# A change to a kernel

A Trainium2 kernel in raw Bass. Each change is traced through the code before it is run; then its result is given, and at the end why.

## The inputs

The reference program's inputs, by name, type and shape:

~~~text
x: float32 [8, 256, 512]
ctx_2048: float32 [8, 256, 512]
L0_xattn_Wq: float32 [512, 512]
L0_xattn_Wk: float32 [128, 512]
L0_xattn_Wv: float32 [128, 512]
L0_xattn_Wfc: float32 [512, 512]
L0_xattn_bfc: float32 [512]
L0_ffn_gate_weight: float32 [8, 512]
L0_ffn_gate_w: float32 [8, 352, 512]
L0_ffn_up_w: float32 [8, 352, 512]
L0_ffn_down_w: float32 [8, 512, 352]
L0_ffn_sh_gate_w: float32 [704, 512]
L0_ffn_sh_up_w: float32 [704, 512]
L0_ffn_sh_down_w: float32 [512, 704]
~~~

## The kernel

This version passes the check below. Parts that the changes do not touch are left out, as marked.

~~~python
from contextlib import ExitStack
import concourse.bass as bass
from concourse import mybir
F32 = mybir.dt.float32
BF16 = mybir.dt.bfloat16
I32 = mybir.dt.int32
F16 = mybir.dt.float16
ALU = mybir.AluOpType
ACT = mybir.ActivationFunctionType
AX = mybir.AxisListType
P = 128
D = 512
KD = D // P
BATCH, SEQ = 8, 256
T = BATCH * SEQ
TILES = T // P
HEADS, GROUPS, HD = 32, 8, 16
HPG = HEADS // GROUPS
SCALE = HD ** -0.5
# ... lines 20 to 33 left out
BLOCKS, BT = 4, 512
TPB = BT // P
KQ = 1 + KD
PARTS_Q = (0, 0, 1)
PARTS_K = (0, 1, 0)
STACK = len(PARTS_Q) * HD
ROWS = STACK + 2
SIDES, SIDE = 2, P // 2
MG, HH, UB = 2, 2, BT // SEQ
UG = MG * UB
UNITS = BLOCKS * KD
NM = 2 * SIDES * MG * HH * UB
# ... lines 46 to 52 left out
FREE = 16
# ... lines 54 to 58 left out
def build(nc, x, ctxT, wqT, wkvT, wfcT, bfc, gwT, wgu, wdn, out):
    def dram(name, shape, dt=F32):
        return nc.dram_tensor(name, shape, dt, kind="Internal").ap()
    q_parts = dram("q_parts", (2, KD, BLOCKS, P, BT), F16)
    k_parts = dram("k_parts", (2, BLOCKS, P, BT), F16)
    o_parts = dram("o_parts", (BLOCKS, KD, P, BT))
    o_sums = dram("o_sums", (BLOCKS, KD, MG * HPG, BT))
    o_recs = dram("o_recs", (BLOCKS, KD, MG * HPG, BT))
# ... lines 67 to 77 left out
    with ExitStack() as ctx:
# ... lines 79 to 93 left out
        def dn_place(e, part):
            at = 2 * (DN0 + e * DN_W if e < NE else SHDN0 + (e - NE) * DN_W) + part * DN_W
# ... lines 96 to 100 left out
        q_words, k_words, v_words, p_words = MG * HH * BT // 2, MG * BT // 2, TPB * GROUPS * VW, 2 * HPG * SEQ
        P3_0 = SHGU0 - (KD * D + 4 * D + D)
        at = 0
        q_st = [words(at + s * q_words, q_words).bitcast(F16).rearrange("p (g h t) -> p g h t", g=MG, h=HH) for s in range(4)]
        at += 4 * q_words
        probs = [words(at + s * p_words, p_words).rearrange("p (k n) -> p k n", k=2) for s in range(2)]
        at += 2 * p_words
        v_res = [words(at + n * v_words, v_words).rearrange("p (a g c) -> p a g c", a=TPB, g=GROUPS) for n in range(BLOCKS)]
        at += BLOCKS * v_words
        P1_0 = at
        assert at <= GU0 + HELD * GU_W
        at = DN0 + (NE - HELD) * DN_W
        KV_0 = at
        k_st = [words(at + s * k_words, k_words).bitcast(F16).rearrange("p (g t) -> p g t", g=MG) for s in range(4)]
        at += 4 * k_words
        assert at <= P3_0
        x_in = [words(at + s * TPB * D, TPB * D).rearrange("p (a d) -> p a d", a=TPB) for s in range(3)]
        at += 3 * TPB * D
        xnT = [words(at + s * KD * BT, KD * BT).bitcast(F16).rearrange("p (s k t) -> p s k t", s=2, k=KD) for s in range(2)]
        at += 2 * KD * BT
        cxT = [words(at + s * KD * BT, KD * BT).rearrange("p (k t) -> p k t", k=KD) for s in range(2)]
        at += 2 * KD * BT
        assert at <= SHGU0 + SH * (GU_W + DN_W)
        at = P1_0
        wq_sb = words(at, KD * D).rearrange("p (k n) -> p k n", k=KD)
        at += KD * D
        wkv_sb = words(at, KD * 2 * P).rearrange("p (k n) -> p k n", k=KD)
        at += KD * 2 * P
        wq_words = words(at, KD * D)
        wq16 = wq_words.bitcast(F16).rearrange("p (s k n) -> p s k n", s=2, k=KD)
        at += KD * D
        parts = [words(at + s * BT, BT).bitcast(F16).rearrange("p (s t) -> p s t", s=2) for s in range(3)]
        at += 3 * BT
        max_stage = [words(at + s * HALF, HALF) for s in range(4)]
        at += 4 * HALF
        assert at <= KV_0
        assert P1_0 + HALF <= GU0 + HELD * GU_W
        stage_p2 = [words(P1_0, HALF), words(P3_0 + KD * D, HALF)]
        stage_p3 = [words(KV_0 + s * HALF, HALF) for s in range(2)] + [words(DN0 + DN_W, HALF)]
        assert KV_0 + 2 * HALF <= P3_0
        assert KV_0 + 4 * k_words + 2 * D <= P3_0
        V_LAST = P1_0 - v_words
        assert V_LAST >= GU0 + (HELD - 1) * GU_W and P1_0 + 2 * D <= GU0 + HELD * GU_W and v_words == 2 * D
# ... lines 144 to 150 stand in the diff
        oT = [words(at + s * D, D).rearrange("p (k t) -> p k t", k=KD) for s in range(TPB)]
        oT_rows = [words(at + s * D, D) for s in range(TPB)]
        at += TPB * D
        bfc_sb = words(at, D)
        at += D
        assert at == SHGU0
        rows = sb("rows", [P, 8 * D])
        def row(i):
            return rows[:, i * D:(i + 1) * D]
        ident = sb("ident", [P, P])
        tri = sb("tri", [P, P])
        ones = sb("ones", [P, P])
        lower = sb("lower", [P, NE // 2, NE // 2])
        iota_f = sb("iota_f", [P, SLOTS + 1])
        gw_sb = sb("gw_sb", [P, KD, NE])
        zero_row = sb("zero_row", [P, D])
        ln16_sb = sb("ln16_sb", [P, D])
        dn_tail = sb("dn_tail", [P, D])
        dn_max = sb("dn_max", [P, NE + SH])
        dn_max_all = sb("dn_max_all", [NE + SH, 1])
        dn_exp = sb("dn_exp", [P, NE + SH], I32)
        dn_scale_i = sb("dn_scale_i", [P, NE + SH], I32)
        dn_inv_i = sb("dn_inv_i", [P, NE + SH], I32)
        dn_scale, dn_inv = dn_scale_i[:].bitcast(F32), dn_inv_i[:].bitcast(F32)
        h_sum = sb("h_sum", [P, 2])
        h_scale_i = sb("h_scale_i", [P, 2], I32)
        h_scale = h_scale_i[:].bitcast(F32)
        h_root = sb("h_root", [P, 2])
        half_max = sb("half_max", [P, CUTS])
        w_max = sb("w_max", [P, NE + SH])
        w_max_all = sb("w_max_all", [NE + SH, 1])
        w_exp = sb("w_exp", [P, NE + SH], I32)
        w_scale_i = sb("w_scale_i", [P, NE + SH], I32)
        w_inv_i = sb("w_inv_i", [P, NE + SH], I32)
        w_scale, w_inv = w_scale_i[:].bitcast(F32), w_inv_i[:].bitcast(F32)
        inv_slot = sb("inv_slot", [P, SLOTS + 1, 2])
        inv_now = sb("inv_now", [P, 2, 2])
# ... lines 188 to 195 left out
        o_st = [rows[:, 2 * D * s:2 * D * (s + 1)].rearrange("p (g t) -> p g t", g=MG) for s in range(2)]
# ... lines 197 to 247 left out
        sum_sb = tile_cmp[:, P:2 * P]
# ... lines 249 to 286 left out
        st_ld = [sem(f"st_ld{s}") for s in range(4)]
        kones, v_ones = sem("kones"), sem("v_ones")
        max_ready, max_done, mxt_ready = sem("max_ready"), sem("max_done"), sem("mxt_ready")
        nm_first, nm_done, rec_done = sem("nm_first"), sem("nm_done"), sem("rec_done")
        nm_in = [sem(f"nm_in{s}") for s in range(4)]
        st_ready, exp_done, pv_ready, pv_evac = sem("st_ready"), sem("exp_done"), sem("pv_ready"), sem("pv_evac")
        sum_ld, rec_st, chunk_ld, chunk_st = sem("sum_ld"), sem("rec_st"), sem("chunk_ld"), sem("chunk_st")
        chunk_done, CHUNK_SEEN = wq_low, KD
        O_ST = 16 * (HPG + 1)
        attn_st = [sem(f"attn_st{s}") for s in range(2)]
# ... lines 297 to 345 left out
        def _(sp):
# ... lines 347 to 351 left out
                    for k in range(KD):
                        sp.dma_start(wkv_sb[:, k, :], wkvT[:, k, :]).then_inc(c_first[k], 16)
                        sp.dma_start(cxT[s][:, k, :], ctxT[n, :, k, :]).then_inc(c_first[k], 16)
                else:
                    sp.dma_start(cxT[s], ctxT[n]).then_inc(c_ld[s], 16)
            def load_x_block(n):
                if n >= 3:
                    sp.wait_ge(xT_ready, TPB * (n - 2))
                sp.dma_start(x_in[n % 3], x_blocks[n]).then_inc(x_ld[n % 3], 16)
            def load_half(h):
                if h >= 4:
                    sp.wait_ge(half_max_done, h - 3)
                sp.dma_start(max_stage[h % 4], wgu[h // 2, :, h % 2 * HALF:(h % 2 + 1) * HALF]).then_inc(max_ld[h % 4], 16)
            load_ctx(0)
            for s in range(2):
                sp.dma_start(wq_sb[:, 2 * s:2 * s + 2, :], wqT[:, 2 * s:2 * s + 2, :]).then_inc(wq_ld[s], 16)
            sp.wait_ge(c_first[KD - 1], 32)
            load_x_block(1)
            load_ctx(1)
            for h in range(2):
                load_half(h)
            load_x_block(2)
            for h in range(2, 4):
                load_half(h)
            def store_parts(n, l):
                sp.wait_ge(rest_done, KQ + KQ * n + l + 1)
                dst = k_parts[:, n] if l == 0 else q_parts[:, l - 1, n]
                par = (KQ * n + l) % 3
                sp.dma_start(dst.rearrange("s p t -> p s t"), parts[par]).then_inc(parts_st[par], 16)
            def load_ring(i):
                if i >= 3:
                    sp.wait_ge(dn_max_done, i - 2)
                sp.dma_start(dn_raw(i % 3), wdn[i]).then_inc(ring_ld[i % 3], 16)
            def load_down(e):
                if e < NE - 1:
                    sp.dma_start(dn_raw(e + 1), wdn[e]).then_inc(dn_ld_late if e in (5, 6) else dn_ld, 16)
                else:
# ... lines 389 to 405 stand in the diff
                    load_ctx(n + 2)
                if n == 1:
                    load_x_block(3)
                for l in range(KQ):
                    store_parts(n, l)
                    if KQ * n + l + 4 < CUTS:
                        load_half(KQ * n + l + 4)
                    if (n, l) in first_units:
                        if n == 1:
                            for b in range(3):
                                sp.wait_ge(parts_st[b], FREE + 16 * len(range(b, KQ, 3)))
                            sp.wait_ge(kones, 2 * 4)
                        load_unit(0, first_units[n, l])
            for b in range(3):
                sp.wait_ge(parts_st[b], FREE + 16 * len(range(b, BLOCKS * KQ, 3)))
            sp.wait_ge(kq_ready, KQ * BLOCKS)
            def nm_rows(v):
                sp.wait_ge(nm_done, v + 1)
                for part in range(2):
                    sp.dma_start(q_st[v % 4][STACK + part:STACK + part + SIDE + 1:SIDE].rearrange("a g h t -> a (g h t)"),
                                 nm[v % 2][:, part, :]).then_inc(nm_in[v % 4], 16)
            def store_attn(u):
                sp.wait_ge(pv_evac, MG * (u + 1))
                n, m, st = u // KD, u % KD, o_st[u % 2]
                sp.dma_start(o_sums[n, m].rearrange("(g c) t -> c g t", c=HPG),
                             st[HD:HD + VW * (HPG - 1) + 1:VW]).then_inc(attn_st[u % 2], 16)
                for c in range(HPG):
                    sp.dma_start(o_parts[n, m].rearrange("(g c d) t -> c d g t", g=MG, c=HPG)[c],
                                 st[VW * c:VW * c + HD]).then_inc(attn_st[u % 2], 16)
            nm_rows(1)
# ... lines 436 to 446 stand in the diff
                sp.wait_ge(chunk_st, 16 * KD * (t // TPB + 1))
                sp.dma_start(oT_rows[t % TPB], attnT_dram[t].rearrange("p k t -> p (k t)")).then_inc(a_ld[t % TPB], 16)
            def load_res_rows(b, s):
                sp.dma_start(res_in[s], xb_dram[bass.ds(b * 2 + s, 1)].rearrange("o p d -> (o p) d")).then_inc(r_ld[s], 16)
            for u in range(12, 16):
                if u + 2 < UNITS:
                    nm_rows(u + 2)
                for i in {12: (0, 1, 2), 13: (3, 4), 14: (6, 7, 8)}.get(u, ()):
                    load_ring(i)
                if u == 15:
                    sp.wait_ge(attn_st[0], FREE + O_ST * UNITS // 2)
                    for s in range(2):
                        sp.wait_ge(xb_st[s], 16 * TILES // 2)
                    for s in range(2):
# ... lines 461 to 473 stand in the diff
                sp.wait_ge(ln16_done, t + 1)
                sp.dma_start(tile_of(xnT_dram, t), ln16[s]).then_inc(lnt_stored[s], 16)
            def store_x2(t, s):
                sp.wait_ge(x2_done, t + 1)
                sp.dma_start(tile_of(x2_dram, t), x2_sb[s]).then_inc(x2_stored[s], 16)
            def store_xn2(t, s):
                sp.wait_ge(ln2_done, t + 1)
                sp.dma_start(tile_of(xn2_dram, t), xn2_sb[s]).then_inc(xn2_stored[s], 16)
            for t in range(TILES - 2):
                if t + TPB < TILES:
                    load_attn(t + TPB)
# ... lines 485 to 490 stand in the diff
                store_lnT(t - 2, t % 2)
                store_x2(t, t % 2)
                sp.wait_ge(fc_ready, t - 1)
                sp.wait_ge(lnt_stored[t % 2], FREE + 16)
                sp.dma_start(first_xT[t % 2], xnT_dram[t % 2]).then_inc(sx_ld[t % 2], 16)
                store_xn2(t, t % 2)
            def h_rows(w):
                s = w % 2
                sp.wait_ge(h_cut, w + 1)
                if w >= 2:
                    sp.wait_ge(dn_done, w - 1)
                sp.dma_start(hT[s][:].rearrange("p a j t -> p (a j) t"), h_sb[s][:].bitcast(F16),
                             transpose=True).then_inc(hT_ld[s], 16)
            store_lnT(TILES - 2, 0)
            h_rows(0)
            store_lnT(TILES - 1, 1)
            for s in range(2):
                sp.wait_ge(lnt_stored[s], FREE + 16 * TILES // 2)
                sp.wait_ge(x2_stored[s], FREE + 16 * TILES // 2)
                sp.wait_ge(xn2_stored[s], FREE + 16 * TILES // 2)
            def load_shared(t, s):
                sp.dma_start(xT[s], tile_of(xnT_dram, t)).then_inc(sx_ld[s], 16)
            def load_res_x2(t, s):
                sp.dma_start(tok_in[s], tile_of(x2_dram, t)).then_inc(x2_ld[s], 16)
            def store_base(t, s):
                sp.wait_ge(y_evac, 2 * t + 2)
                sp.dma_start(tile_of(x2_dram, t), tok_in[s]).then_inc(base_st[s], 16)
            for t in range(2):
                load_shared(t + 2, t)
            for w in range(B0):
                t, c = w // 2, w % 2
                if c == 1 and 2 <= t < EARLY - 2:
                    sp.wait_ge(u_ready, w + 1)
                    load_shared(t + 2, t % 2)
                if w >= 4 and c == 0:
                    store_base(t - 2, t % 2)
# ... lines 527 to 576 left out
            def store_pair(m, side):
                store_out(m + side * EARLY, late_done(m) if side else early_done(m), 2 * m + side)
            def load_pair(m, side):
                if m < EARLY:
                    load_res(m + side * EARLY, 2 * m + side)
            for w in range(C0, TOTAL):
# ... lines 583 to 601 left out
                if m == 0:
                    store_slots(w - B0 - 2, w % 2)
                    if c == 1:
                        for first in range(2):
                            for side in range(2):
                                load_pair(first, side)
# ... lines 608 to 614 left out
        def _(pool):
# ... lines 616 to 633 left out
            for n in range(BLOCKS):
                nc.gpsimd.memset(v_res[n], 0.0).then_inc(v_ones, 1)
                pool.wait_ge(v_ones, 2 * n + 1)
                nc.gpsimd.memset(v_res[n][:, :, :, HD:HD + 1], 1.0).then_inc(v_ones, 1)
            pool.wait_ge(v_ones, 2 * BLOCKS)
            pool.wait_ge(ln_done, 2 * TPB)
            for s in range(4):
                for side in range(SIDES):
                    nc.gpsimd.memset(k_st[s][SIDE * side + SIDE // 2:SIDE * (side + 1)], ONE).then_inc(kones, 1)
            pool.wait_ge(kones, 4 * SIDES)
# ... lines 644 to 653 left out
                nc.gpsimd.dma_start(stage_p3[h % 3], wgu[h // 2, :, h % 2 * HALF:(h % 2 + 1) * HALF]).then_inc(gu_ld[h % 3], 16)
            def scaled_weights(c):
                return stage_p2[c % 2] if c < CUTS_P2 else stage_p3[(c - CUTS_P2) % 3], w_scale[:, cut_order[c] // 2:cut_order[c] // 2 + 1]
            def scale_weights(c):
                stage, scale = scaled_weights(c)
                pool.wait_ge(gu_first, c + 1)
                nc.gpsimd.tensor_tensor(stage, stage, scale.broadcast_to([P, HALF]), ALU.mult).then_inc(gu_scaled, 1)
            def pool_cuts(c):
                return c + 1 if c < CUTS_P2 else CUTS_P2 + (c - CUTS_P2) // 2 + 1
            def second_part(c):
                stage, _ = scaled_weights(c)
                high, low = cut_place(cut_order[c])
                pool.wait_ge(gu_scaled, pool_cuts(c))
                nc.gpsimd.tensor_tensor(low, stage, high, ALU.subtract).then_inc(gu_cut, 1)
                pool.wait_ge(gu_cut, pool_cuts(c))
            def cut_weights(c):
                stage, scale = scaled_weights(c)
                high, _ = cut_place(cut_order[c])
                pool.wait_ge(gu_ld[c % 2], 16 * (c // 2 + 1))
                nc.gpsimd.tensor_tensor(high, stage, scale.broadcast_to([P, HALF]), ALU.mult).then_inc(gu_first, 1)
                scale_weights(c)
                second_part(c)
                if c + 2 < CUTS_P2:
                    load_cut(c + 2)
            pool.wait_ge(kq_ready, KQ * BLOCKS)
            pool.wait_ge(scale_done, 1)
            for b in range(3):
                pool.wait_ge(parts_st[b], FREE + 16 * len(range(b, BLOCKS * KQ, 3)))
            for c in range(2):
                load_cut(c)
            def load_x(t):
                if t >= 2:
                    pool.wait_ge(xb_st[t % 2], t // 2 * 16)
                nc.gpsimd.dma_start(xb_sb[t % 2], x_tiles[t]).then_inc(xb_ld[t % 2], 16)
            def add_bias(t):
                pool.wait_ge(xb_ld[t % 2], t // 2 * 16 + 16)
# ... lines 690 to 707 stand in the diff
            def scale_chunk(i, loaded):
                n, m, s = i // KD, i % KD, chunk_set(i)
                pool.wait_ge(chunk_ld, 32 * loaded)
                nc.gpsimd.tensor_tensor(chunk_raw[s], chunk_raw[s], chunk_rec[s], ALU.mult).then_inc(chunk_done, 1)
                pool.wait_ge(chunk_done, CHUNK_SEEN + i + 1)
                nc.gpsimd.dma_start(attnT_dram[n * TPB:(n + 1) * TPB, :, m, :].rearrange("a p t -> p a t"),
                                    chunk_raw[s].rearrange("p (a t) -> p a t", a=TPB)).then_inc(chunk_st, 16)
            pool.wait_ge(w_fc, 48)
            load_x(0)
# ... lines 717 to 738 stand in the diff
                for j, raw in enumerate(pieces):
                    scaled = nc.gpsimd.tensor_tensor(raw, raw, dn_scale[:, e:e + 1].broadcast_to([P, n]), ALU.mult)
                scaled.then_inc(dn_scaled, 1)
                pool.wait_ge(dn_scaled, count)
                for j, raw in enumerate(pieces):
                    part = nc.gpsimd.tensor_tensor(dn_place(e, 1)[:, j * n:(j + 1) * n], raw,
# ... lines 745 to 755 stand in the diff
                if h == 0:
                    for i in range(last, last + 2):
                        load_chunk(i)
                if h % 2 == 0:
                    scale_weights(c)
                    second_part(c)
                else:
                    pool.wait_ge(gu_cut_v, h // 2 + 1)
                if h == 1:
                    for i in range(last, last + 2):
                        scale_chunk(i, last + 2)
                    for i in range(last + 2, last + 4):
                        load_chunk(i)
                if h == 3:
                    for i in range(last + 2, last + 4):
                        scale_chunk(i, last + 4)
                if h + 3 < 2 * HELD:
                    load_held(h + 3)
            for c in range(SH):
                dn_second(NE + c, c + 1, [dn_raw((NE + c) % 3)])
            pool.wait_ge(pre_ready, 1)
            nc.gpsimd.iota(lane_iota, [[1, P]], base=0, channel_multiplier=0,
                           allow_small_or_imprecise_dtypes=True).then_inc(iotas, 1)
            nc.gpsimd.iota(tok_id, [[P, TILES]], base=0, channel_multiplier=1,
                           allow_small_or_imprecise_dtypes=True).then_inc(iotas, 1)
            def gather_slot(m):
                if m >= 2:
                    pool.wait_ge(xt_ready, m - 1)
                nc.gpsimd.indirect_dma_start(
                    out=slot_in[m % 2], out_offset=None, in_=xn2_rows,
                    in_offset=bass.IndirectOffsetOnAxis(ap=slot_tok[:, m:m + 1], axis=0)).then_inc(slot_ld[m % 2], 16)
            pool.wait_ge(toks_done, 1)
            for s in range(2):
                pool.wait_ge(xn2_stored[s], FREE + 16 * TILES // 2)
            for m in range(SLOTS):
                gather_slot(m)
            for s in range(2):
                pool.wait_ge(y_st[s], FREE + 16 * ((SLOTS + 1 - s) // 2))
            for q in range(2 * EARLY):
# ... lines 795 to 799 left out
                for to, idx in ((gather_1[q], p1_i), (gather_2[q], p2_i)):
                    nc.gpsimd.indirect_dma_start(
                        out=to, out_offset=None, in_=slot_y,
                        in_offset=bass.IndirectOffsetOnAxis(ap=idx[:, t:t + 1], axis=0)).then_inc(gat_ld[q % 4], 16)
        @block.scalar
        def _(act):
            act.dma_start(x_in[0], x_blocks[0]).then_inc(x_ld[0], 16)
            for stored in parts_st + lnt_stored:
                act.sem_inc(stored, FREE)
            act.wait_ge(consts, 2)
            def cut_first(n, l):
# ... lines 811 to 814 left out
                act.wait_ge(parts_st[par], FREE + 16 * uses)
# ... lines 816 to 824 left out
            def neg_max_rows(v, s, par):
                act.wait_ge(nm_done, v + 1)
                for part in range(2):
                    act.dma_start(q_st[s][STACK + part:STACK + part + SIDE + 1:SIDE].rearrange("a g h t -> a (g h t)"),
                                  nm[par][:, part, :]).then_inc(nm_in[s], 16)
# ... lines 830 to 838 left out
            def v_out(n):
                act.wait_ge(v_ready, n + 1)
                act.wait_ge(v_ones, 2 * n + 2)
                nc.scalar.copy(v_res[n][:, :, :, 0:HD],
# ... lines 843 to 882 left out
            def attn_out(p):
                u, g = p // MG, p % MG
                act.wait_ge(pv_ready, UB * (p + 1))
                act.wait_ge(attn_st[u % 2], FREE + O_ST * (u // 2))
                nc.scalar.copy(o_st[u % 2][:, g, :], bank[6]).then_inc(pv_evac, 1)
            for G in range(UNITS * UG):
                n = G // (UG * KD)
# ... lines 890 to 898 left out
            attn_out(UNITS * MG - 1)
            def lnt_out(t, s, stored):
                act.wait_ge(lnt_ready, t + 1)
                act.wait_ge(lnt_stored[s], stored * 16 + FREE)
                nc.scalar.activation(ln16[s][:, 0:D], bank[4 + s][:], ACT.Copy, scale=X_SCALE)
                nc.scalar.copy(lnT[s], bank[4 + s][:]).then_inc(lnt_evac, 1)
            def gate_out(t, s):
                act.wait_ge(gate_ready, t + 1)
                nc.scalar.copy(logits[:, bass.ds(t, 1), :], bank[6 + s][:, 0:NE].unsqueeze(1)).then_inc(gate_evac, 1)
# ... lines 908 to 914 left out
            def dn_first(e, pieces):
                for j, raw in enumerate(pieces):
                    n = DN_W // len(pieces)
                    part = nc.scalar.activation(dn_place(e, 0)[:, j * n:(j + 1) * n], raw, ACT.Copy, scale=dn_scale[:, e:e + 1])
                part.then_inc(dn_high, 1)
            def first_part(h):
                if h >= 2 * (HELD - 1):
                    act.wait_ge(chunk_st, 16 * UNITS)
# ... lines 923 to 1011 left out
        def _(pe):
# ... lines 1013 to 1025 left out
                if a == TPB - 1:
                    mm.then_inc(v_ready, 1)
            def project_q(n, m, between=None):
                if n > 0:
                    pe.wait_ge(rest_done, n * KQ + Q_BANKS[n][m] + 1)
                else:
                    pe.wait_ge(wq_low, m + 1)
                if n == BLOCKS - 1 and m == KD - 1:
                    pe.wait_ge(rest_done, (n + 1) * KQ + 2)
                if n == BLOCKS - 1 and Q_BANKS[n][m] == 3:
                    pe.wait_ge(nm_done, 1)
                if Q_BANKS[n][m] == 4:
                    pe.wait_ge(kq_read, n + 2)
                for k in range(KD):
                    for i, (xp, wp) in enumerate(((0, 0), (0, 1), (1, 0))):
                        mm = nc.tensor.matmul(bank[Q_BANKS[n][m]], wq16[:, wp, k, m * P:(m + 1) * P], xnT[n % 2][:, xp, k, :],
                                              start=(k == 0 and i == 0), stop=(k == KD - 1 and i == 2))
                    if k == KD - 1:
                        mm.then_inc(kq_ready, 1)
                    if between is not None and k % 2 == 1:
                        between(k // 2)
            def top_transpose(c, at):
                nc.tensor.transpose(at[0:1, 0:P], kq_max[:, c:c + 1], ident[:]).then_inc(kq_t, 1)
            def top_back(i, at):
                pe.wait_ge(kq_row_done, i + 1)
                nc.tensor.transpose(at[:, P:P + 1], kq_row[i % 2], ident[0:1, 0:1]).then_inc(kq_tt, 1)
            def max_fill(v, s, j, qt, banks=(0, 2)):
                two = banks[0] != banks[1]
                if not (isinstance(v, int) and v == 0 and j == 0 and qt == 0):
                    pe.wait_ge(max_done, v * (2 * UG) + (2 * j + qt - (1 if two else 0)))
                g, b = j // UB, j % UB
                for side in reversed(range(SIDES)):
                    for h in range(HH):
                        lo, hi = SIDE * side, SIDE * side + STACK
                        mm = nc.tensor.matmul(bank[banks[qt] + side][:, h * SEQ:(h + 1) * SEQ],
                                              q_st[s][lo:hi, g, h, b * SEQ + qt * P:b * SEQ + (qt + 1) * P],
                                              k_st[s][lo:hi, g, b * SEQ:(b + 1) * SEQ], start=True, stop=True,
# ... lines 1063 to 1069 stand in the diff
            def x_transpose(n, a):
                if n < 2:
                    pe.wait_ge(ln_done, n * TPB + a + 1)
                else:
                    pe.wait_ge(ln_pool, (n - 2) * TPB + a + 1)
                if n > 0 and a >= 2:
                    pe.wait_ge(rest_done, n * KQ + a)
                for k in range(KD):
                    tr = nc.tensor.transpose(bank[XT_BANKS[a]][:, k * P:(k + 1) * P],
                                             x_in[n % 3][:, a, k * P:(k + 1) * P], ident[:])
                tr.then_inc(xT_ready, 1)
            for n in range(BLOCKS):
                last = n == BLOCKS - 1
                project_k(n)
                if n == 0:
                    for a in range(TPB):
                        x_transpose(0, a)
                    project_v(0, 0)
                    project_v(0, 1)
                    pe.wait_ge(consts, 2)
                    pe.wait_ge(wq_square, 1)
                    top_transpose(WQ, bank[3])
                    project_v(0, 2)
                    top_back(0, bank[3])
                    pe.wait_ge(kq_max_done, 1)
                    top_transpose(0, bank[4])
                    project_v(0, 3)
                else:
                    if last:
                        pe.wait_ge(rest_done, n * KQ + 4)
                        max_transpose(0, 0, to=3)
                    for a in range(TPB):
                        x_transpose(n, a)
                    pe.wait_ge(v_free, n + 1)
                    project_v(n, 0)
                    project_v(n, 1)
                    pe.wait_ge(rest_done, n * KQ + KQ)
# ... lines 1107 to 1119 left out
            def score_fill(G, f):
                u, j = G // UG, G % UG
                s, g, b, kt, side = u % 4, j // UB, j % UB, f // 2, f % 2
                if G * FILLS + f >= 2:
                    pe.wait_ge(exp_done, G * FILLS + f - 1)
                lo, hi = SIDE * side, SIDE * side + ROWS
                nc.tensor.matmul(bank[4 + side].rearrange("p (h t) -> p h t", h=HH),
                                 k_st[s][lo:hi, g, b * SEQ + kt * P:b * SEQ + (kt + 1) * P],
                                 q_st[s][lo:hi, g, :, b * SEQ:(b + 1) * SEQ], start=True, stop=True,
                                 tile_position=(lo, 0)).then_inc(st_ready, 1)
            def pv_part(G, kt):
                u, j = G // UG, G % UG
# ... lines 1132 to 1135 left out
                v_now = v_res[u // KD][:, b * UB + kt, MG * (u % KD) + g, :]
# ... lines 1137 to 1150 left out
            for G in range(UNITS * UG):
                u, j = G // UG, G % UG
# ... lines 1153 to 1161 left out
                if G + 1 < UNITS * UG:
                    if j == UG - 1:
# ... lines 1164 to 1169 left out
                if G + 1 < UNITS * UG:
                    score_fill(G + 1, 1)
                if j == 0 and has_next:
                    pe.wait_ge(nm_done, u + 1)
                    if G == UG:
# ... lines 1175 to 1185 left out
            LAST = UNITS * UG - 1
            pv_part(LAST, 1)
            pe.wait_ge(max_done, UNITS * 2 * UG)
# ... lines 1189 to 1257 left out
            def shared_gu(c):
                def columns(part, k, which):
                    at = 2 * (SHGU0 + c * GU_W) + part * GU_W + (2 * k + which) * F
                    return weights16[:, at:at + F]
                return columns
            def shared_dn(c):
                return lambda part, j: dn_place(NE + c, part)[:, j * D:(j + 1) * D]
            def routed_gu(m):
                off = pe.value_load(gu_off[0:1, bass.ds(m, 1)], min_val=0, max_val=(NE - 1) * 2 * GU_W)
                return lambda part, k, which: weights16[:, bass.ds(off + (2 * GU0 + part * GU_W + (2 * k + which) * F), F)]
            def routed_dn(m):
                off = pe.value_load(dn_off[0:1, bass.ds(m, 1)], min_val=0, max_val=(NE - 1) * 2 * DN_W)
                return lambda part, j: weights16[:, bass.ds(off + (2 * DN0 + part * DN_W + j * D), D)]
# ... lines 1271 to 1302 left out
            def early_tile(t, s, n, first=None, second=None):
                early_up(t, s, n, 0)
                if first is not None:
                    first()
# ... lines 1307 to 1311 left out
            early_tile(2, 0, 1, first=count_tokens)
            early_tile(3, 1, 1)
            early_tile(4, 0, 2)
            early_tile(5, 1, 2, first=fill_table)
# ... lines 1316 to 1331 left out
            early_tile(EARLY - 1, 1, EARLY // 2 - 1, first=lambda: slot_transpose(0, 0, 0),
# ... lines 1333 to 1390 left out
        def _(dve):
# ... lines 1392 to 1414 left out
            for stored in attn_st + x2_stored + xn2_stored + y_st:
                dve.sem_inc(stored, FREE)
# ... lines 1417 to 1437 left out
            def reduce(v, par, j, qt, banks=(0, 2)):
                dve.wait_ge(max_ready, v * (2 * UG) + (2 * j + qt + 1))
                to = mx[par].rearrange("p (a g h b q) -> p a g h b q", a=SIDES, g=MG, h=HH, b=UB)
                nc.vector.tensor_reduce(to[:, :, j // UB, :, j % UB, qt],
                                        psum[:, banks[qt] * 512:(banks[qt] + 2) * 512]
                                        .rearrange("p (a h k) -> p a h k", a=SIDES, h=HH),
# ... lines 1444 to 1448 left out
            def top_of_all(i, at):
# ... lines 1450 to 1452 left out
                nc.vector.tensor_copy(kq_row[i % 2], kq_all[i % 2].broadcast_to([1, P])).then_inc(kq_row_done, 1)
# ... lines 1454 to 1528 left out
                    norm_block(1 + n)
                for l in range(1, KQ):
                    if v >= 0:
                        reduce(v, v, l - 1, 0, (6, 6))
                        if l > 1:
                            cut_rest(n, l - 1)
                        reduce(v, v, l - 1, 1, (6, 6))
                    else:
                        cut_rest(n, l)
                    if n == 1 and l == 2:
                        norm_block(3)
                if v >= 0:
                    cut_rest(n, KQ - 1)
            links = first_link.count[0]
            def sum_recs(n):
                dve.wait_ge(sum_ld, 16 * (n + 1))
                nc.vector.reciprocal(sum_sb, sum_sb).then_inc(rec_done, 1)
            def dn_abs_max(i):
                dve.wait_ge(ring_ld[i % 3], 16 * (i // 3 + 1))
                nc.vector.tensor_reduce(dn_max[:, i:i + 1], dn_raw(i % 3), AX.X, ALU.max,
                                        apply_absolute_value=True).then_inc(dn_max_done, 1)
            assert CUTS == KQ * BLOCKS
            link = chain(links)
            def expert_scales():
                dve.wait_ge(w_max_tt, 1)
                link(nc.vector.tensor_scalar(w_max[:], bank[7][:, P:P + NE + SH], 2.0 ** -100, None, ALU.max))
                link(nc.vector.tensor_scalar(w_exp[:], w_max[:].bitcast(I32), 0.5, float(127 << 22), ALU.mult, ALU.add))
                link(nc.vector.tensor_scalar(w_exp[:], w_exp[:], 0x7F800000, None, ALU.bitwise_and))
                nc.vector.tensor_scalar(w_scale_i[:], w_exp[:], -1.0, float((2 * 127 + TOP_EXP) << 23), ALU.mult, ALU.add)
                nc.vector.tensor_scalar(w_inv_i[:], w_exp[:], float((TOP_EXP + 10) << 23), None,
                                        ALU.subtract).then_inc(scale_done, 1)
            for G in range(UNITS * UG):
                u, j = G // UG, G % UG
                has_max, has_next = u + 2 < UNITS, u + 1 < UNITS
                if not has_max:
                    dn_abs_max((u - UNITS + 2) * UG + j)
                if has_max:
# ... lines 1566 to 1572 stand in the diff
                    nc.vector.tensor_reduce(w_max[:], half_max[:].rearrange("p (e h) -> p e h", h=2), AX.X,
                                            ALU.max).then_inc(w_max_done, 1)
                    dve.wait_ge(w_max_t, 1)
                    nc.vector.tensor_reduce(w_max_all[:], bank[7][0:NE + SH, 0:P], AX.X, ALU.max).then_inc(w_max_b0, 1)
                    dve.wait_ge(w_max_b0, 1)
                    nc.vector.tensor_copy(w_max_first, w_max_all[:].broadcast_to([NE + SH, P])).then_inc(w_max_b, 1)
                if has_max:
                    reduce(u + 2, u % 2, j, 1)
                if G == 2:
                    expert_scales()
            links += link.count[0]
            dn_abs_max(2 * UG)
            dn_abs_max(2 * UG + 1)
            def cut_rows(t, s):
                dve.wait_ge(lnt_evac, t + 1)
                nc.vector.scalar_tensor_tensor(ln16[s][:, D:2 * D], bank[4 + s], X_SCALE, ln16[s][:, 0:D],
                                               ALU.mult, ALU.subtract).then_inc(ln16_done, 1)
            def residual_norm(t, s, n):
                link = chain(t * LN2_STEPS + links)
                dve.wait_ge(fc_ready, t + 1)
                dve.wait_ge(r_ld[s], n * 16 + 16)
                dve.wait_ge(x2_stored[s], n * 16 + FREE)
                if t == 0:
                    dve.wait_ge(attn_st[1], FREE + O_ST * UNITS // 2)
                    dve.wait_ge(pv_evac, UNITS * MG)
                nc.vector.tensor_tensor(x2_sb[s], bank[2 + s][:], res_in[s], ALU.add).then_inc(x2_done, 1)
                dve.wait_ge(x2_done, t + 1)
                link(nc.vector.bn_stats(stats[:, 0, :], x2_sb[s]))
                link(nc.vector.bn_aggr(mv[:, 0, :], stats[:, 0, :]))
                nc.vector.tensor_scalar(var_e[:, 0:1], mv[:, 0, 1:2], EPS, None, ALU.add).then_inc(var_done, 1)
                if not (isinstance(t, int) and t < 2):
                    cut_rows(t - 2, s)
                dve.wait_ge(std_done, t + (BLOCKS + 1))
                newton(link, 1, rstd[:, 0:1])
                dve.wait_ge(xn2_stored[s], n * 16 + FREE)
                nc.vector.tensor_scalar(xn2_sb[s], x2_sb[s], mv[:, 0, 0:1], rstd[:, 0:1],
                                        ALU.subtract, ALU.mult).then_inc(ln2_done, 1)
# ... lines 1610 to 1621 left out
            nc.vector.tensor_copy(w_max_rows, dn_max_all[:].broadcast_to([NE + SH, P])).then_inc(w_max_b, 1)
# ... lines 1623 to 1639 left out
            def bc(ap, axis, n):
                shape = list(ap.shape)
                return ap.unsqueeze(axis).broadcast_to(shape[:axis] + [n] + shape[axis:])
# ... lines 1643 to 1681 left out
            def compare_groups():
                for s in range(2):
                    dve.wait_ge(xn2_stored[s], FREE + 16 * TILES // 2)
                    dve.wait_ge(lnt_stored[s], FREE + 16 * TILES // 2)
# ... lines 1686 to 1795 left out
            def dn_second(e, pieces):
                dve.wait_ge(dn_high, SH + e + 1)
                n = DN_W // len(pieces)
                for j, raw in enumerate(pieces):
                    part = nc.vector.scalar_tensor_tensor(dn_place(e, 1)[:, j * n:(j + 1) * n], raw, dn_scale[:, e:e + 1],
                                                          dn_place(e, 0)[:, j * n:(j + 1) * n], ALU.mult, ALU.subtract)
                part.then_inc(dn_cut, 1)
# ... lines 1803 to 1885 left out
            def slot_evac(m, s):
# ... lines 1887 to 1892 left out
                nc.vector.tensor_copy(inv_now[:, s:s + 1, :], inv_slot[:, bass.ds(m, 1), :]).then_inc(xt_evac, 1)
            def slot_result(m, s, n):
                dve.wait_ge(dn_done, m + (B0 + 1))
                dve.wait_ge(y_factor, m + (B0 + 1))
                dve.wait_ge(y_st[s], n * 16 + FREE)
# ... lines 1898 to 1916 left out
            def slot_inv(m, s):
                dve.wait_ge(y_factor, m + (B0 - 1))
                nc.vector.tensor_copy(inv_now[:, s:s + 1, :], inv_slot[:, bass.ds(m, 1), :]).then_inc(xt_evac, 1)
# ... lines 1920 to 2036 left out
def _inputs(x, ctx, Wq, Wk, Wv, Wfc, bfc, gate, gate_w, up_w, down_w, sh_gate, sh_up, sh_down):
# ... lines 2038 to 2040 left out
    def dims_first(w):
        return np.ascontiguousarray(w.reshape(GROUPS, HD, D).transpose(1, 0, 2).reshape(-1, D))
    def sides_first(w):
        return np.ascontiguousarray(w.reshape(KD, MG, SIDES, HH, HD, D).transpose(0, 4, 2, 1, 3, 5).reshape(-1, D))
    ctxT = np.ascontiguousarray(ctx.reshape(T, D).T.reshape(KD, P, BLOCKS, BT).transpose(2, 1, 0, 3))
# ... lines 2046 to 2074 left out
~~~

## The check

Each version is built for the chip and then run in the instruction-level simulator with its race detector on. The run must end, and the outputs must be finite and agree with the reference within bounds. A version can fail by a data race, a semaphore race, a deadlock, NaN or inf, wrong values, a read of memory that it has not written, or a refusal by the build. The simulator fills memory that was never written with NaN and refuses most reads of bytes that still belong to an earlier tile.

## Change 1, to the kernel above

~~~diff
--- before.py
+++ after.py
@@ -144,7 +144,7 @@
         chunk_at = [KV_0 + 4 * k_words, P1_0, V_LAST]
         chunk_raw, chunk_rec = [words(at, D) for at in chunk_at], [words(at + D, D) for at in chunk_at]
         def chunk_set(i):
-            return 0 if i < 6 else 1 if i < 3 * KD else 1 + i % 2
+            return i % 2 if i < 3 * KD else 1 + i % 2
         at = P3_0
         wfc_sb = words(at, KD * D).rearrange("p (k n) -> p k n", k=KD)
         at += KD * D
@@ -389,17 +389,16 @@
                     for j, to in enumerate((zero_row, ln16_sb, dn_tail)):
                         sp.dma_start(to[:], wdn[e, :, j * D:(j + 1) * D]).then_inc(dn_ld_last, 16)
             def load_unit(n, m):
+                q_of = [q_parts[part, m, n].rearrange("(d a x) t -> a d (x t)", d=HD, a=SIDES) for part in range(2)]
+                k_of = k_parts[:, n].rearrange("s (d a x) t -> a d s (x t)", d=HD, a=KD)[m]
                 for side in range(SIDES):
-                    for i in range(len(PARTS_Q)):
-                        at = SIDE * side + HD * i
-                        sp.dma_start(
-                            q_st[m][at:at + HD].rearrange("d g h t -> d (g h t)"),
-                            q_parts[PARTS_Q[i], m, bass.ds(n, 1)]
-                            .rearrange("o (d a x) t -> (o a) d (x t)", d=HD, a=SIDES)[side]).then_inc(st_ld[m], 16)
-                        sp.dma_start(
-                            k_st[m][at:at + HD].rearrange("d g t -> d (g t)"),
-                            k_parts[PARTS_K[i], bass.ds(n, 1)]
-                            .rearrange("o (d a x) t -> (o a) d (x t)", d=HD, a=KD)[m]).then_inc(st_ld[m], 16)
+                    at = SIDE * side
+                    sp.dma_start(q_st[m][at:at + 2 * HD].rearrange("d g h t -> d (g h t)"),
+                                 q_of[0][side].unsqueeze(1).broadcast_to([HD, 2, HH * MG * BT])).then_inc(st_ld[m], 16)
+                    sp.dma_start(k_st[m][at:at + 2 * HD].rearrange("d g t -> d (g t)"), k_of).then_inc(st_ld[m], 16)
+                    at += 2 * HD
+                    sp.dma_start(q_st[m][at:at + HD].rearrange("d g h t -> d (g h t)"), q_of[1][side]).then_inc(st_ld[m], 16)
+                    sp.dma_start(k_st[m][at:at + HD].rearrange("d g t -> d (g t)"), k_of[:, 0, :]).then_inc(st_ld[m], 16)
             first_units = {(1, 2): 0, (2, 1): 1, (2, 3): 2, (3, 2): 3}
             for n in range(BLOCKS):
                 if n + 2 < BLOCKS:
@@ -436,11 +435,22 @@
             sp.dma_start(wfc_sb, wfcT).then_inc(w_fc, 16)
             sp.dma_start(bfc_sb, bfc.partition_broadcast(P)).then_inc(w_fc, 16)
             sp.dma_start(gw_sb[:], gwT).then_inc(w_fc, 16)
+            def load_sums(n):
+                for s in range(2):
+                    sp.wait_ge(attn_st[s], FREE + O_ST * KD // 2 * (n + 1))
+                sp.dma_start(sum_sb, o_sums[n].rearrange("m h (q t) -> (m h q) t", t=P)).then_inc(sum_ld, 16)
+            def store_recs(n):
+                sp.wait_ge(rec_done, n + 1)
+                sp.dma_start(o_recs[n].rearrange("m h (q t) -> (m h q) t", t=P), sum_sb).then_inc(rec_st, 16)
             for u in range(1, UNITS - 3):
                 nm_rows(u + 1)
                 sp.wait_ge(pv_ready, u * UG)
                 load_unit((u + 3) // KD, (u + 3) % KD)
                 store_attn(u - 1)
+                if u in (5, 9):
+                    load_sums(u // KD - 1)
+                if u in (6, 10):
+                    store_recs(u // KD - 1)
             def load_attn(t):
                 if t >= TPB:
                     sp.wait_ge(fc_ready, t - TPB + 1)
@@ -461,13 +471,15 @@
                         load_res_rows(0, s)
                 store_attn(u)
                 if u == 13:
+                    load_ring(5)
+                    load_sums(u // KD - 1)
+                if u == 14:
+                    load_ring(9)
+                    store_recs(u // KD - 1)
                     sp.wait_ge(gu_cut, CUTS_P2)
                     for t in range(TPB):
                         load_attn(t)
-                if u == 13:
-                    load_ring(5)
-                if u == 14:
-                    load_ring(9)
+            load_sums(BLOCKS - 1)
             def tile_of(dram_tiles, t):
                 return dram_tiles[bass.ds(t, 1)].rearrange("o p d -> (o p) d")
             def store_lnT(t, s):
@@ -485,6 +497,8 @@
                 if t >= 2:
                     store_lnT(t - 2, t % 2)
                 store_x2(t, t % 2)
+                if t == 3:
+                    store_recs(BLOCKS - 1)
                 load_res_rows(t // 2 + 1, t % 2)
                 store_xn2(t, t % 2)
             for t in range(TILES - 2, TILES):
@@ -690,18 +704,11 @@
                 nc.gpsimd.tensor_tensor(xb_sb[t % 2], xb_sb[t % 2], bfc_sb, ALU.add).then_inc(xb_done, 1)
                 pool.wait_ge(xb_done, t + 1)
                 nc.gpsimd.dma_start(xb_dram[t], xb_sb[t % 2]).then_inc(xb_st[t % 2], 16)
-            def load_sums(n):
-                for s in range(2):
-                    pool.wait_ge(attn_st[s], FREE + O_ST * KD // 2 * (n + 1))
-                nc.gpsimd.dma_start(sum_sb, o_sums[n].rearrange("m h (q t) -> (m h q) t", t=P)).then_inc(sum_ld, 16)
-            def store_recs(n):
-                pool.wait_ge(rec_done, n + 1)
-                nc.gpsimd.dma_start(o_recs[n].rearrange("m h (q t) -> (m h q) t", t=P), sum_sb).then_inc(rec_st, 16)
             def load_chunk(i):
                 n, m, s = i // KD, i % KD, chunk_set(i)
                 pool.wait_ge(rec_st, 16 * (n + 1))
-                if i > 0:
-                    pool.wait_ge(chunk_st, 16 * (i - i % 2 if i >= (BLOCKS - 1) * KD else i))
+                if i > 1:
+                    pool.wait_ge(chunk_st, 16 * (i - i % 2))
                 nc.gpsimd.dma_start(chunk_raw[s], o_parts[n, m]).then_inc(chunk_ld, 16)
                 nc.gpsimd.dma_start(chunk_rec[s],
                                     o_recs[n, m].unsqueeze(1).broadcast_to([MG * HPG, HD, BT])).then_inc(chunk_ld, 16)
@@ -717,22 +724,16 @@
             for t in range(TILES):
                 if t < CUTS_P2:
                     pool.wait_ge(nm_done, t + 3)
-                i = t - TPB - 1
-                if i >= 0:
-                    load_chunk(i)
-                if t % TPB == 0 and t > 0:
-                    load_sums(t // TPB - 1)
                 if t < CUTS_P2:
                     cut_weights(t)
                 if t + 1 < TILES:
                     load_x(t + 1)
                 add_bias(t)
-                if i >= 0:
-                    scale_chunk(i, i + 1)
-                if t % TPB == 0 and t > 0:
-                    store_recs(t // TPB - 1)
-            load_chunk(3 * KD - 1)
-            scale_chunk(3 * KD - 1, 3 * KD)
+            for first in range(0, 3 * KD, 2):
+                for i in range(first, first + 2):
+                    load_chunk(i)
+                for i in range(first, first + 2):
+                    scale_chunk(i, first + 2)
             def dn_second(e, count, pieces):
                 pool.wait_ge(dn_high, count)
                 n = DN_W // len(pieces)
@@ -745,11 +746,9 @@
                                                    dn_place(e, 0)[:, j * n:(j + 1) * n], ALU.subtract)
                 part.then_inc(dn_cut, 1)
             pool.wait_ge(pv_evac, UNITS * MG)
-            load_sums(BLOCKS - 1)
             pool.wait_ge(dn_max_done, NE + SH)
             for h in range(3):
                 load_held(h)
-            store_recs(BLOCKS - 1)
             last = (BLOCKS - 1) * KD
             for c in range(CUTS_P2, CUTS):
                 h = c - CUTS_P2
@@ -1063,7 +1062,7 @@
                                               tile_position=(lo, 0))
                 mm.then_inc(max_ready, 1)
             def unit_ready(v, s, n):
-                pe.wait_ge(st_ld[s], (n + 1) * (16 * 2 * SIDES * len(PARTS_Q)))
+                pe.wait_ge(st_ld[s], (n + 1) * (16 * 2 * SIDES * 2))
             def max_transpose(v, par, to):
                 pe.wait_ge(max_done, v * (2 * UG) + 2 * UG)
                 nc.tensor.transpose(bank[to][0:NM, MXT:MXT + P], mx[par], ident[:]).then_inc(mxt_ready, 1)
@@ -1566,7 +1565,7 @@
                     reduce(u + 2, u % 2, j, 0)
                 if j == 0 and has_next:
                     neg_max_part(u + 1, (u + 1) % 2)
-                if j == UG - 1 and u % KD == 1 and u > 1:
+                if j == 1 and u % KD == 2 and u > KD:
                     sum_recs(u // KD - 1)
                 if G == 1:
                     dve.wait_ge(half_max_done, CUTS)
~~~

### Trace

1. Hunks in order.
 - `chunk_set`: chunks 0 to 11 alternate between sets 0 and 1 (before: set 0 for i<6, then set 1).
 - `load_unit`: eight small DMAs plus four become four DMAs per side, two of them covering 32 partitions; touches `q_st`, `k_st`, `st_ld`.
 - SP gains `load_sums`, `store_recs`, called at u=5,9 and u=6,10; touches `sum_sb`, `o_sums`, `o_recs`, `sum_ld`, `rec_st`.
 - SP tail: sums 2 at u=13, recs 2 at u=14, `load_attn` moved to u=14, then `load_sums(3)`.
 - SP fc loop: `store_recs(3)` at t=3.
 - Pool: its copies of these functions go; `load_chunk` waits `16 * (i - i % 2)`.
 - Pool: chunks 0 to 11 run in pairs after the t loop.
 - Pool: the `load_sums(3)` and `store_recs(3)` calls go.
 - PE: `unit_ready` counts 16*2*SIDES*2.
 - DVE: `sum_recs` moves to j=1 of u=6,10,14.

2. `load_unit`, layout. `q_parts[part, m, n]` is (128, 512); "(d a x) t -> a d (x t)" with d=16, a=2 gives x=4 and rows of 2048. `q_of[0][side]` repeated gives [16, 2, 2048] for a destination of [32, 2048]; 2048 = HH*MG*BT. Element order puts q0[d] in partitions at+2d and at+2d+1. `k_of` has a=4, x=2, so [16, 2, 1024], placing k0[d] at at+2d and k1[d] at at+2d+1. The last 16 rows hold q1[d] against k0[d]. The product sums q0k0 + q0k1 + q1k0, the same three terms as PARTS_Q and PARTS_K, in another row order. A DMA source may repeat, by the Trainium skill's DMA page, so the step of 0 is legal. The shape pair 3-D source to 2-D destination also has a counterpart in the `chunk_rec` load ([8, 16, 512] into [128, 512]). Values close.

3. `st_ld` count. Per unit: 2 sides * 4 DMAs * 16 = 128. The wait is (n+1)*(16*2*2*2) = (n+1)*128. Each wait asks for the full total, and reloading still follows `sp.wait_ge(pv_ready, u * UG)`. Rows 32 to 47 of each side of `k_st` are preset to ONE by Pool; the printed `sp.wait_ge(kones, 2 * 4)` precedes the first load. Closed.

4. `sum_sb` on SP: is the buffer free when it is reloaded? The sequence by u is: u=5 `load_sums(0)`; DVE `sum_recs(0)` at u=6; SP u=6 `store_recs(0)`, a DMA reading `sum_sb` with `.then_inc(rec_st, 16)`; SP u=9 `load_sums(1)`, a DMA writing the whole of `sum_sb` (4*8*4 = 128 partitions by 128 columns). The only waits in `load_sums(1)` are `sp.wait_ge(attn_st[s], FREE + O_ST * KD // 2 * (n + 1))`. These count attention stores, not `rec_st`.

5. Could something order it indirectly? Between u=6 and u=9, SP waits on `nm_done`, `pv_ready`, `pv_evac` and `rec_done`. `rec_done` is the reciprocal, before the store. The printed wait on `rec_st` is Pool's `pool.wait_ge(rec_st, 16 * (n + 1))` in `load_chunk`, now after the whole t loop. Its consequence reaches SP only through `chunk_st` in `load_attn`, at u=14. Before the change Pool's `load_chunk(3)` at t=8 waited `rec_st` 16 just ahead of `load_sums(1)`; that ordering went with the move.

6. Does sharing SP's queue help? The Trainium skill's DMA page says that nothing orders DMAs across the 16 engines and that the ordering available is the completion semaphore. Within one ring it does say an earlier descriptor has finished reading when a later one completes, so with matching partition splits the bytes may well survive on silicon. That is not a semaphore order, and the passing code does not rely on it: `load_x` waits `xb_st` before refilling `xb_sb`, although store and load are both on Pool's queue. So the store of recs 0 and the load of sums 1 are unordered accesses to `sum_sb`. The same pair recurs with recs 1 (u=10) and sums 2 (u=13).

7. `load_sums(3)` after u=15: `load_attn(0..3)` waits `chunk_st` 64, which chunks 0 to 3 meet with `rec_st` 16. Recs 2 needs 48, so this reload is also not ordered.

8. Set 0 against `stage_p3`. Set 0 sits at KV_0 + 4*k_words = KV_0+2048, to KV_0+3072 words (k_words = 512). The three pieces of width D in `load_down` give DN_W = 1536; the input shapes give F = 352, so GU_W = 8F and HALF = 4F = 1408. `stage_p3[1]` is KV_0+1408 to KV_0+2816 and overlaps set 0, with all of `chunk_raw[0]`. Chunk 10 is now in set 0; its store reads `chunk_raw[0]`. No later `load_chunk` intervenes before `load_held(1)`; the printed waits are `pv_evac` and `dn_max_done`. Neither follows chunk 10's `chunk_st`. Formerly set 0 ended with chunk 5, and the later `load_chunk` waits covered it. The head of `load_held` is left out, so a wait inside it cannot be excluded; on the printed lines no wait orders this pair.

9. Set 1 at P1_0 against `stage_p2[0]`, also at P1_0. All cuts below CUTS_P2 finish inside the t loop, as `second_part` waits `gu_cut`. Chunk 1 comes after it. The later held weights there follow `act.wait_ge(chunk_st, 16 * UNITS)`. Closed.

10. Pairing. `load_chunk(2)` and `(3)` wait `chunk_st` 32; `(10)` and `(11)` wait 160; `(12)` and `(13)` wait 192. `scale_chunk(i, first + 2)` waits `chunk_ld` 64 for the first pair and 384 for the last. Each wait is the full total of what is issued. Closed.

11. Deadlock. Can SP and Pool block each other at u=14? `store_recs(2)` is issued before `load_attn`, so Pool's chunks 8 to 11 get `rec_st` 48. `load_attn` needs `chunk_st` 64, which needs the t loop and recs 0; the t loop needs `nm_done` up to CUTS_P2+2, and SP issues `nm_rows(15)` at u=13. `store_recs(3)` at t=3 needs DVE's last `sum_recs`, whose line is left out; no cycle shows. DVE's `sum_recs(0)` at u=6 waits `sum_ld` 16, issued at SP u=5 once units 0 to 3 are stored, and `store_attn(3)` is in SP's u=4 trip. No cycle shows here either.

12. Weighing. The layout, counts and chunk waits hold. The first certain fault is the reload of `sum_sb` at u=9 with `store_recs(0)` still unordered, since SP has no wait on `rec_st`; a possible second is chunk 10's store against `load_held(1)`. The later one depends on a line left out, the first does not. The forecast is a data race, with the reservation that the detector might accept same-queue order for the first pair.

Verdict before the run: it fails with a data race (chance of passing: 10 in 100).

### Result

The version deadlocked.

~~~text
DeadlockException: Deadlock detected!
simulate(): machine quiescent with 51 timeline(s) still parked — deadlock:
  core 0 I-1467: parked on SemWait { wait: SyncWait { sync_type: semaphore, id: 179, ant_name: Some("rec_st"), wait_mode: sem_ge_imm, wait_value: Some(48), wait_reg: None }, receive_overhead_ns: 8 }
  core 0 I-2705: parked on SemWait { wait: SyncWait { sync_type: semaphore, id: 132, ant_name: Some("var_done"), wait_mode: sem_ge_imm, wait_value: Some(5), wait_reg: None }, receive_overhead_ns: 8 }
  core 0 I-446: parked on SemWait { wait: SyncWait { sync_type: semaphore, id: 107, ant_name: Some("dn_max_done"), wait_mode: sem_ge_imm, wait_value: Some(3), wait_reg: None }, receive_overhead_ns: 0 }
  core 0 I-5470: parked on SemWait { wait: SyncWait { sync_type: semaphore, id: 149, ant_name: Some("kq_t"), wait_mode: sem_ge_imm, wait_value: Some(21), wait_reg: None }, receive_overhead_ns: 29 }
[cut]
~~~

## Trying a fix

The printed part of the message shows `dn_max_done` awaited at 3, which is SP's `load_ring(5)` (5 - 2), and `rec_st` at 48, Pool's `load_chunk(8)`; the rest is cut. At u=14 DVE runs `dn_abs_max(0)` and `(1)`, then the moved `sum_recs(2)` at j=1 awaits `sum_ld` 48. SP issues that load at u=13 only after `load_ring(5)`, which needs `dn_abs_max(2)` at j=2. The new order of those two calls closes the cycle, so the sums must go first. Two orders taken as missing are added as well: `load_sums(n)` waits for `rec_st` 16*n before it refills `sum_sb`, which also orders successive `rec_st` increments, and, as `load_held(1)` overwrites set 0, Pool waits for chunk 10's store.

~~~diff
--- before.py
+++ after.py
@@ -437,4 +437,6 @@
             sp.dma_start(gw_sb[:], gwT).then_inc(w_fc, 16)
             def load_sums(n):
+                if n > 0:
+                    sp.wait_ge(rec_st, 16 * n)
                 for s in range(2):
                     sp.wait_ge(attn_st[s], FREE + O_ST * KD // 2 * (n + 1))
@@ -472,6 +474,6 @@
                 store_attn(u)
                 if u == 13:
+                    load_sums(u // KD - 1)
                     load_ring(5)
-                    load_sums(u // KD - 1)
                 if u == 14:
                     load_ring(9)
@@ -747,4 +749,5 @@
                 part.then_inc(dn_cut, 1)
             pool.wait_ge(pv_evac, UNITS * MG)
+            pool.wait_ge(chunk_st, 16 * 3 * KD)
             pool.wait_ge(dn_max_done, NE + SH)
             for h in range(3):
~~~

Besides its added wait, `load_sums(2)` needs only stores of units 0 to 11, already issued, so DVE can pass j=1 and reach the third maximum. The added waits ask for stores that SP or Pool issued earlier: `rec_st` 16, 32, 48 and `chunk_st` 192. They add no cycle. The remaining risk is the left-out place of DVE's last `sum_recs` against `store_recs(3)` at t=3, or a race on a left-out line that the deadlock hid. Chance of passing: 80 in 100.

The patched version passed the check.

The run confirms that the deadlock is gone, and it was not run on a chip. The patch cures the cycle and keeps the move to SP. It also adds two waits that the report does not name, and no run tested either of them alone. Calling the `chunk_st` order missing guesses at the left-out head of `load_held`. The `sum_sb` pair passed u=9 unreported.

## Why change 1 failed

The rule comes from the code: each queue meets its waits in program order, and a cycle of such waits never ends. Before the change Pool issued the load of sums 2 and `sum_recs(2)` ran at u=13, ahead of DVE's first `dn_abs_max`, so the ring loads on SP could hold up neither. By the printed waits a chip would hang too: the Trainium skill's page on hangs names unsatisfiable semaphore waits as a cause.

The trace in hindsight. Step 11 went wrong. It tested `sum_recs(0)` at u=6 and closed with "No cycle shows here either", without running DVE's u=14, where `dn_abs_max((u - UNITS + 2) * UG + j)` shares the trips with `sum_recs`. It also took for granted that SP reaches `store_recs(2)`. Comparing the count that `load_ring(5)` asks for with the calls DVE has made by j=1 would have shown the cycle.

Step 12 called the `sum_sb` reload of steps 4 to 7 the first certain fault. SP's program gets past u=9 and u=10 before it stops, and the report is a deadlock, so no race on that pair was reported there. The missing `rec_st` wait is correctly read, but step 6's reservation weighed more than the verdict gave it. Within one ring a later packet's write comes after an earlier packet's read, and both DMAs are on SP's queue with the same 128 by 128 shape on `sum_sb`. Across engines nothing is ordered.

The patched version waits for `rec_st` and, for step 8's chunk 10 pair, for `chunk_st`. Its pass therefore does not tell whether either pair was a fault without the wait, and the head of `load_held` is not printed.

To carry over. When a transfer moves to another issuing queue and its consumer moves to another loop trip, count each wait queued ahead of both in that exact trip, the last occurrence included, where the consumer's loop may take a different branch.
